# A change to a kernel

A Trainium2 kernel in raw Bass. Each change is traced through the code before it is run; then its result is given, and at the end why.

## The inputs

The reference program's inputs, by name, type and shape:

~~~text
L0_attn_u: float32 [8, 512, 128]
L0_attn_dt: float32 [64]
L0_attn_A: float32 [64]
L0_attn_Bmat: float32 [128, 64]
L0_attn_C: float32 [64, 128]
L0_attn_D: float32 [128]
L0_attn_norm_w: float32 [128]
L0_ffn_w_red: float32 [128, 16]
L0_ffn_wg: float32 [8, 16]
L0_ffn_W1: float32 [8, 128, 256]
L0_ffn_b1: float32 [8, 256]
L0_ffn_W2: float32 [8, 256, 128]
L0_ffn_b2: float32 [8, 128]
L0_c: float32 [8, 128]
L0_wmod: float32 [128, 768]
L1_attn_Wq: float32 [1024, 128]
L1_attn_Wk: float32 [1024, 128]
L1_attn_Wv: float32 [1024, 128]
L1_attn_Wlr: float32 [32, 128]
L1_attn_Wbeta: float32 [32, 128]
L1_attn_Wo: float32 [128, 1024]
L1_attn_W_in_init: float32 [1, 64, 16, 64]
L1_attn_W_out_init: float32 [1, 64, 16, 64]
L1_ffn_Wg: float32 [128, 8]
L1_ffn_W1: float32 [8, 128, 512]
L1_ffn_b1: float32 [8, 512]
L1_ffn_W2: float32 [8, 512, 128]
L1_ffn_b2: float32 [8, 128]
L1_c: float32 [8, 128]
L1_wmod: float32 [128, 768]
~~~

## The kernel

This version passes the check below. Parts that the changes do not touch are left out, as marked.

~~~python
from contextlib import ExitStack
import concourse.bass as bass
from concourse import mybir
ALU = mybir.AluOpType
ACT = mybir.ActivationFunctionType
AX_X = mybir.AxisListType.X
F32 = mybir.dt.float32
BF16 = mybir.dt.bfloat16
I32 = mybir.dt.int32
ds = bass.ds
P = 128
B, L, C = 8, 512, 128
BP = B // 2
CH = 64
NC = L // CH
T = BP * NC
TU = T - BP
W8 = NC * C
S = 64
# ... lines 20 to 23 left out
H, D = 16, 64
HP = H // 2
HD = H * D
# ... lines 27 to 51 left out
def program(nc, A):
    ctx = ExitStack()
    with ctx:
# ... lines 55 to 58 left out
        x_sb = sb("x_sb", [P, T * C])
        mod = [sb(f"mod{l}", [P, BP * 6 * C]) for l in range(2)]
        ident = sb("ident", [P, P])
        ones_f = sb("ones_f", [P, P])
        hT = sb("hT", [P, (T + 1) * P])
        w_qkv = sb("w_qkv", [P, 3 * HD])
        w_o = sb("w_o", [P, HP * C])
        small = sb("small", [P, 512])
        masks = sb("masks", [P, 4 * P], BF16)
        before, before_own, all_ones, own_ones = (masks[:, n * P:(n + 1) * P] for n in range(4))
# ... lines 69 to 76 left out
        sums, var, rstd = small[:, 0:T], small[:, 32:32 + T], small[:, 64:64 + T]
        ln_eps, rms_eps = small[:, 96:97], small[:, 97:98]
        dt2, a2, dts, decay = (small[:, 98 + n:99 + n] for n in range(4))
        dt_terms = small[:, 102:106]
        mod_cols = [small[:, 448 + 32 * l:480 + 32 * l] for l in range(2)]
        psum = ctx.enter_context(nc.psum_tensor("psum", [P, 4096], F32))
        ps = [psum[:, 1024 * i:1024 * (i + 1)] for i in (0, 2, 1, 3)]
        xc = view(0, T * C)
        xn = [[view(2048 * k + 1024 * u, W8) for u in range(2)] for k in range(2)]
        h_rows = [view(4096 + 1024 * u, W8) for u in range(2)]
        sq = view(6144, W8)
        rms, ups = ([view(7168 + 1024 * k + L * u, L) for u in range(2)] for k in range(2))
        stats = view(9216, 6 * T)
        xs = [view(9472 + 1024 * u, W8) for u in range(2)]
# ... lines 91 to 139 left out
        back1 = view(0, 2 * BP * W8)
        h_dram = [nc.dram_tensor(f"h_rows{f}", (B * L, C), F32, kind="Internal").ap() for f in range(2)]
        o_dram = nc.dram_tensor("o_rows", (TILES0 * P, C), F32, kind="Internal").ap()
        y_dram = nc.dram_tensor("y_rows", (P + 2 * B * L, C), F32, kind="Internal").ap()
        group_stats, group_mv, group_rstd, group_bias = (small[:, a:b] for a, b in ((0, 24), (24, 32), (32, 36), (36, 40)))
        qk = [view(2048 * u, 2048) for u in range(2)]
        th = [view(4096 + 1024 * u, 1024) for u in range(2)]
        vT = [view(6144 + 1024 * u, 1024) for u in range(2)]
        v_tok = [view(8192 + 1024 * u, 1024) for u in range(2)]
        p_tok, k_tok, g_tok = view(10240, 1024), view(11264, 1024), view(12288, 1024)
        oT, w_outT = view(13312, 1024), view(14336, 1024)
        zs_at, eye_at = 15360, 23488
        zs = [view(zs_at + 2048 * u, 2048) for u in range(2)]
        wd, lr = view(19456, 1024), view(20480, 1024)
        eye = view(eye_at, D)
        back = [view(21504 + 512 * u, BP * C) for u in range(2)]
        group_x, t_tok = view(22528, BP * C), view(23040, BP * 64)
        own_f, w_lb = view(23296, P), view(23424, 64)
        w_in = [view(23552 + 2048 * bp, 1024) for bp in range(BP)]
        w_out = [view(24576 + 2048 * bp, 1024) for bp in range(BP)]
# ... lines 160 to 166 stand in the diff
        wm_in = [sem(f"wm_in{l}") for l in range(2)]
        fr_measured, fr_var, fr_std, fr_rates, fr_normed, fr_normed_too, fr_turned, fr_hT = (
            [sem(f"fr_{n}{k}") for k in range(2)] for n in ("measured", "var", "std", "rates", "normed", "normed_too", "turned", "hT"))
        fr_back, fr_rows = sem("fr_back"), sem("fr_rows")
        consts_made, dve_step, pool_step = sem("consts_made"), sem("dve_step"), sem("pool_step")
        cond_tanh, cond_spread = sem("cond_tanh"), sem("cond_spread")
        mod_mm, mod_out, cols_set = sem("mod_mm"), sem("mod_out"), sem("cols_set")
        ln_scaled, h_ready = sem("ln_scaled"), sem("h_ready")
        a0_exp, a0_par, a0_sq, a0_up, a0_rms, a0_rec, a0_scaled, a0_scan, a0_spread, a0_y, a0_gates, a0_shifted, a0_added = (
            sem("a0_" + n) for n in ("exp", "par", "sq", "up", "rms", "rec", "scaled", "scan", "spread", "y", "gates", "shifted", "added"))
        a1_w, wlb_in = sem("a1_w"), sem("wlb_in")
        group_taken, group_measured, group_var, group_std, group_rated, group_normed, group_turned, group_hT, group_tok, group_tanh, group_summed, group_rates = (
            sem("group_" + n) for n in ("taken", "measured", "var", "std", "rated", "normed", "turned", "hT", "tok", "tanh", "summed", "rates"))
        own_set = sem("own_set")
        pe_z, pe_a, pe_vt, pe_kt, pe_pv, pe_pq, pe_pk, pe_pt, pe_ow, pe_wt, pe_gout, pe_y, pe_gin = (
            sem("pe_" + n) for n in ("z", "a", "vt", "kt", "pv", "pq", "pk", "pt", "ow", "wt", "gout", "y", "gin"))
        w_set, eye_set = sem("w_set"), sem("eye_set")
        z_maxed, z_added, pa_done, s_done, am_done = (sem(n) for n in ("z_maxed", "z_added", "pa_done", "s_done", "am_done"))
# ... lines 185 to 201 left out
        o_stored = [sem(f"o_stored{u}") for u in range(2)]
        back_in = [sem(f"back_in{u}") for u in range(2)]
        hot_made = sem("hot_made")
        out_sem = sem("out_sem")
        block = ctx.enter_context(nc.Block())
        def tiles(ap, i, n=NC):
            return ap[:, ds(i * (n * C), n * C)].rearrange("p (t c) -> p t c", c=C)
        def mod_of(l, bp, j):
            return mod[l][:, ds(bp * (6 * C) + j * C, C)]
        def over_tiles(ap, n=NC):
            return ap.unsqueeze(1).to_broadcast([P, n, C])
        def finish(eng, n):
            eng.drain().then_inc(phase_end, 1)
            eng.wait_ge(phase_end, 5 * n)
        def after(eng, sem, n):
            if n > 0:
                eng.wait_ge(sem, n)
        def tile_of(t):
            return t % BP * NC + t // BP
        def slot(r, j):
            return 4 * (j // 2) + 2 * r + j % 2
        def apart(eng):
            eng.sem_inc(passed, 1)
        def experts_of(eng, g):
            four = eng.value_load(t_exp_i[0:1, ds(g, 1)], min_val=0, max_val=E ** GRP - 1)
            return [((four >> (3 * t)) & (E - 1)).with_bounds(min_val=0, max_val=E - 1) for t in range(GRP)]
        @block.sync
        def _(sp):
            col = lambda v: v.rearrange("(a b) -> a b", b=1)
            row = lambda v: v.rearrange("(a b) -> a b", a=1)
            def load_x(bp):
                for be in range(2):
                    sp.dma_start(x_sb[be * CH:(be + 1) * CH, bp * W8:(bp + 1) * W8].rearrange("p (t c) -> p t c", c=C),
                                 A["L0_attn_u"][2 * bp + be].rearrange("(t p) c -> p t c", p=CH)).then_inc(x_in[bp], 16)
            load_x(0)
            for l in range(2):
                sp.dma_start(ct[:, 8 * l:8 * l + 8], A[f"L{l}_cT"]).then_inc(c_in, 16)
            for be in range(2):
                half = slice(be * S, be * S + S)
                sp.dma_start(dt2[half], col(A["L0_attn_dt"])).then_inc(dt_in, 16)
                sp.dma_start(a2[half], col(A["L0_attn_A"])).then_inc(dt_in, 16)
            sp.dma_start(wm[0], A["L0_wmod"]).then_inc(wm_in[0], 16)
# ... lines 244 to 261 left out
            wo4 = A["L1_attn_WoT"].rearrange("(j e r d) c -> e r d j c", e=2, r=2, d=D)
            for q in range(2):
                for r in range(2):
                    sp.dma_start(w_o[r * D:(r + 1) * D, q * 512:(q + 1) * 512].rearrange("d (j c) -> d j c", c=C),
                                 wo4[q ^ r, r]).then_inc(a1_w, 16)
            def load_w_in(bp):
                for be in range(2):
                    half = slice(be * 512, be * 512 + 512)
                    for r in range(2):
                        sp.dma_start(w_in[bp][r * D:(r + 1) * D, half].rearrange("d (p c) -> d p c", c=D),
                                     A["W_inT"].rearrange("(p r) d c -> r d p c", r=2)[r]).then_inc(w_set, 16)
            def load_w_out(bp):
                for be in range(2):
                    half = slice(be * 512, be * 512 + 512)
                    for r in range(2):
                        for g in range(2):
                            for q in range(2):
                                sp.dma_start(w_out[bp][q * D:(q + 1) * D, half].rearrange("d (g j r c) -> d g r j c", g=2, r=2, c=D)[:, g, r],
# ... lines 280 to 307 left out
            for n in range(2 * BP):
                r0 = P + n * NC * P
                sp.dma_start(y_dram[r0:r0 + NC * P, :].rearrange("(t p) c -> p t c", p=P),
                             hT[:, T * P:(T + 1) * P].unsqueeze(1).to_broadcast([P, NC, C])).then_inc(y_zeroed, 16)
# ... lines 312 to 324 left out
            for bp in range(BP):
                for k in range(2):
                    r0 = P + k * B * L + bp * NC * P
                    sp.dma_start(back1[:, (2 * bp + k) * W8:(2 * bp + k + 1) * W8].rearrange("p (t c) -> p t c", c=C),
                                 y_dram[r0:r0 + NC * P, :].rearrange("(t p) c -> p t c", p=P)).then_inc(y_in[bp], 16)
            for b in range(B):
                bp, be = divmod(b, 2)
                sp.wait_ge(x_final, bp + 1)
                sp.dma_start(A["out"][b].rearrange("(t p) c -> p t c", p=CH),
                             x_sb[be * CH:(be + 1) * CH, bp * W8:(bp + 1) * W8].rearrange("p (t c) -> p t c", c=C)
                             ).then_inc(out_sem, 16)
            finish(sp, 7)
            sp.wait_ge(out_sem, 16 * B)
        @block.gpsimd
        def _(pool):
            chain = Chain(pool, pool_step)
            chain.link(pool.memset(ident[:, :], 0.0))
            chain.link(pool.memset(ones_f[:, :], 1.0))
            chain.link(pool.memset(ln_eps, LN_EPS))
            chain.link(pool.memset(rms_eps, RMS_EPS))
            chain.link(pool.memset(hT[:, T * P:(T + 1) * P], 0.0))
            chain.link(pool.affine_select(out=ident[:, :], in_=ident[:, :], compare_op=ALU.not_equal, fill=1.0, base=0,
# ... lines 347 to 351 left out
            chain.link(pool.memset(before_own[0:CH, CH:P], 0.0))
            chain.link(pool.memset(own_ones[0:CH, CH:P], 0.0))
            chain.link(pool.memset(own_ones[CH:P, 0:CH], 0.0))
# ... lines 355 to 361 left out
            chain.link(pool.memset(batch_bit[0:CH], 0.0))
            chain.link(pool.memset(batch_bit[CH:P], 1.0))
# ... lines 364 to 368 left out
            for k, bp in FRONT_NORMS:
                pool.wait_ge(fr_rates[k], bp + 1)
                after(pool, fr_turned[k], bp - 1)
                for t in range(ACT_TILES, NC):
                    n = bp * NC + t
                    last = pool.tensor_scalar(xn[k][bp % 2][:, t * C:(t + 1) * C], x_sb[:, n * C:(n + 1) * C],
# ... lines 375 to 379 left out
                    pool.wait_ge(ln_scaled, bp + 1)
                    pool.tensor_tensor(tiles(xc, bp), tiles(xc, bp), over_tiles(mod_of(l, bp, j)), ALU.add).then_inc(h_ready, 1)
            def rows_of(table, n):
                return bass.IndirectOffsetOnAxis(ap=table[:, n:n + 1], axis=0)
            def gather_back(n):
                c, bp = divmod(n, BP)
                after(pool, group_taken, c - 1)
                apart(pool)
                pool.indirect_dma_start(back[c % 2][:, bp * C:(bp + 1) * C], None, o_dram[:, :], rows_of(slot_i, bp * NC + c),
                                        bounds_check=TILES0 * P - 1, oob_is_err=False).then_inc(back_in[c % 2], 16)
            finish(pool, 2)
            for u in range(2):
                pool.wait_ge(h_stored[u], 32)
            for g in range(TILES0 // GRP):
                u = g % 2
                pool.wait_ge(x_turned, g + 1)
                apart(pool)
                for t in range(GRP):
# ... lines 398 to 407 stand in the diff
                w4 = w[t % BP].rearrange("r (b p c) -> r b p c", b=2, c=D)
                d4 = wd[:, tile_of(t) * 32:tile_of(t) * 32 + 32].rearrange("r (b k p) -> r k b p", b=2, k=2)[:, k]
                pool.tensor_tensor(w4, w4, d4.unsqueeze(3).to_broadcast([P, 2, HP, D]), ALU.mult).then_inc(done, 1)
            def decay_out(t):
                pool.wait_ge(pe_ow, t + 1)
                after(pool, wout_new, t - 3)
                decay(w_out, 1, t, wout_dec)
            def decay_in(t):
                pool.wait_ge(pe_z, 2 * t + 2)
                after(pool, win_new, t - 3)
                decay(w_in, 0, t, win_dec)
            def rate(x, k, t, done):
                x3 = x.rearrange("r (h d) -> r h d", d=D)
                pool.tensor_tensor(x3, x3, lr[:, tile_of(t) * 32 + k * H:tile_of(t) * 32 + k * H + H].unsqueeze(2).to_broadcast([P, H, D]),
                                   ALU.mult).then_inc(done, 1)
            def scale_v(t):
                pool.wait_ge(vtok_out, t + 1)
                pool.wait_ge(group_rates, t // BP + 1)
# ... lines 426 to 429 left out
            def normalise_p(t, k, done):
                pool.wait_ge(z_summed, t + 1)
                if t >= TU:
                    z3 = zs[t % 2][:, 0:1024].rearrange("r (h n) -> r h n", n=CH)
                    pool.tensor_tensor(z3, z3, z_rec[t % 2][:, 0:16].unsqueeze(2).to_broadcast([P, 16, CH]), ALU.mult).then_inc(done, 1)
# ... lines 435 to 437 left out
                pool.tensor_tensor(z4, z4, r3.unsqueeze(3).to_broadcast([P, 8, 2, CH]), ALU.mult).then_inc(done, 1)
# ... lines 439 to 441 left out
            def add_y(t):
                pool.wait_ge(y_scaled, t + 1)
                x = x_sb[:, tile_of(t) * C:(tile_of(t) + 1) * C]
# ... lines 445 to 468 left out
            def fetch_rows(e):
                apart(pool)
                for t in range(2):
                    pool.indirect_dma_start(gx1[e][:, t * C:(t + 1) * C], None, h_dram[1][:, :], rows_of(ids_i, e + E * t),
                                            bounds_check=B * L - 1, oob_is_err=False).then_inc(slots_in[e % AHEAD], 16)
            def scatter_rows(e):
                pool.wait_ge(o_ready, TILES0 + 1 + e + 1)
                apart(pool)
                for t in range(2):
                    pool.indirect_dma_start(y_dram[:, :], rows_of(ids_i, e + (2 * E + E * t)), o1_st[e][:, t * C:(t + 1) * C], None,
                                            bounds_check=P + 2 * B * L - 1, oob_is_err=False).then_inc(y_scattered[e % 2], 16)
# ... lines 480 to 489 left out
            with pool.Fori(0, BP) as bp:
                pool.wait_ge(y_sum, bp + 1)
                pool.tensor_tensor(tiles(x_sb, bp), tiles(x_sb, bp), tiles(back1, bp * 2), ALU.add).then_inc(x_final, 1)
            finish(pool, 7)
        @block.scalar
        def _(act):
            act.wait_ge(c_in, 32)
            act.activation(cth, ct, ACT.Tanh, scale=0.5).then_inc(cond_tanh, 1)
            act.wait_ge(dt_in, 64)
            act.activation(dt_terms[:, 0:1], dt2, ACT.Exp, scale=-1.0).then_inc(a0_exp, 1)
            act.wait_ge(a0_par, 1)
            act.activation(decay, dt_terms[:, 3:4], ACT.Exp, scale=-1.0).then_inc(a0_exp, 1)
            act.wait_ge(consts_made, 1)
            def root(k, bp):
                a, b = bp * NC, (bp + 1) * NC
                act.wait_ge(fr_var[k], bp + 1)
                act.activation(rstd[:, a:b], var[:, a:b], ACT.Sqrt, bias=ln_eps, scale=1.0 / C).then_inc(fr_std[k], 1)
            def norm(k, bp):
                act.wait_ge(fr_rates[k], bp + 1)
                after(act, fr_turned[k], bp - 1)
                for t in range(ACT_TILES):
                    n = bp * NC + t
                    last = act.activation(xn[k][bp % 2][:, t * C:(t + 1) * C], x_sb[:, n * C:(n + 1) * C], ACT.Identity,
                                          scale=rstd[:, n:n + 1], bias=sums[:, n:n + 1])
                last.then_inc(fr_normed[k], 1)
            def columns_out(l):
                act.wait_ge(mod_mm, 1 + (2 * BP + 1) * l)
                act.activation(mod_cols[l], ps[1][:, 0:32], ACT.Copy).then_inc(mod_out, 1)
# ... lines 518 to 521 left out
            def first_hT(bp):
                act.wait_ge(cols_set, 1)
                act.wait_ge(fr_turned[0], bp + 1)
                for be in range(2):
                    b = 2 * bp + be
                    last = act.activation(hT[:, bp * W8 + be * L:bp * W8 + (be + 1) * L], ps[bp % 2][:, be * L:(be + 1) * L], ACT.Identity,
                                          scale=mod_cols[0][:, b:b + 1], bias=mod_cols[0][:, B + b:B + b + 1])
                last.then_inc(fr_hT[0], 1)
                after(act, a0_up, bp)
                for be in range(2):
                    b = 2 * bp + be
                    last = act.activation(sq[:, be * L:(be + 1) * L], ps[bp % 2][:, be * L:(be + 1) * L], ACT.Square,
                                          scale=mod_cols[0][:, b:b + 1], bias=mod_cols[0][:, B + b:B + b + 1])
                last.then_inc(a0_sq, 1)
            def rms_root(bp):
                act.wait_ge(a0_up, bp + 1)
                after(act, a0_scaled, bp - 1)
                act.activation(rms[bp % 2], ps[2][:, L:2 * L], ACT.Sqrt, bias=rms_eps, scale=1.0 / C).then_inc(a0_rms, 1)
            def spread_states(bp):
# ... lines 541 to 543 left out
                for be in range(2):
                    half = slice(be * S, be * S + S)
                    last = act.activation(xs[u][half, :].rearrange("r (t e n) -> r t e n", e=2, n=CH)[:, :, be, :],
                                          states[u][half, :].rearrange("r (t n) -> r t n", n=CH), ACT.Copy)
                last.then_inc(a0_spread, 1)
            def second_hT(bp):
                act.wait_ge(fr_turned[1], bp + 1)
                for be in range(2):
                    b = 2 * bp + be
                    last = act.activation(hT[:, bp * W8:(bp + 1) * W8].rearrange("c (t e n) -> c e t n", e=2, n=CH)[:, be],
                                          ps[0][:, be * L:(be + 1) * L].rearrange("c (t n) -> c t n", n=CH), ACT.Identity,
                                          scale=mod_cols[0][:, 2 * B + b:2 * B + b + 1], bias=mod_cols[0][:, 3 * B + b:3 * B + b + 1])
# ... lines 556 to 574 left out
            act.activation(wg_n[0:E, 0:1], wg_t[0:E, 0:1], ACT.Sqrt).then_inc(gw, 1)
# ... lines 576 to 612 left out
            def normalise():
                act.wait_ge(fr_var[0], BP + 1)
                act.activation(rstd, var, ACT.Sqrt, bias=ln_eps, scale=1.0 / C).then_inc(fr_std[0], 1)
                act.wait_ge(fr_rates[0], BP + 1)
                with act.Fori(0, BP) as bp:
                    for t in range(ACT_TILES):
                        last = act.activation(xc[:, ds(bp * W8 + t * C, C)], x_sb[:, ds(bp * W8 + t * C, C)], ACT.Identity,
                                              scale=rstd[:, ds(bp * NC + t, 1)], bias=sums[:, ds(bp * NC + t, 1)])
                    last.then_inc(fr_normed[0], 1)
            def out_of_turn():
                with act.Fori(0, 2) as i:
                    for u in range(2):
                        bp = i * 2 + u
                        act.wait_ge(fr_turned[0], bp + (BP + 1))
                        act.activation(hT[:, ds(bp * W8, W8)], ps[u][:, :], ACT.Copy).then_inc(fr_hT[0], 1)
            with act.Fori(0, TILES0 // GRP // 2) as i:
                for u in range(2):
                    act.wait_ge(hb_ready, i * (2 * GRP) + (u + 1) * GRP)
                    act.activation(hb, hb, ACT.Gelu).then_inc(hg_ready, 1)
                    act.wait_ge(hg_turned, i * 2 + u + 1)
                    act.activation(hgT, ps[2], ACT.Copy).then_inc(hgT_ready, 1)
            finish(act, 3)
            def group_root(c):
                act.wait_ge(group_var, c + 1)
                after(act, group_normed, c)
# ... lines 638 to 651 stand in the diff
                    last = act.activation(hT[:, at:at + CH], ps[1][:, 512 + b * CH:512 + (b + 1) * CH], ACT.Identity,
                                          scale=mod_cols[1][:, b:b + 1], bias=mod_cols[1][:, B + b:B + b + 1])
                last.then_inc(group_hT, 1)
            def group_tanh_of(c):
                act.wait_ge(group_tok, c + 1)
                after(act, group_summed, c)
                act.activation(t_tok, ps[1 if c else 0][:, 512:768], ACT.Tanh, scale=0.5).then_inc(group_tanh, 1)
            def v_out(t):
                act.wait_ge(pe_pv, t + 1)
                after(act, pe_a, t - 1)
                act.activation(vT[t % 2], ps[0], ACT.Copy).then_inc(vT_out, 1)
            def v_tok_out(t):
                act.wait_ge(pe_vt, t + 1)
                after(act, pe_gout, t - 1)
                act.activation(by_pairs(v_tok[t % 2]), by_halves(ps[1]), ACT.Copy).then_inc(vtok_out, 1)
            def q_tanh(t):
                act.wait_ge(pe_pq, t + 1)
                after(act, silu_q, t)
                act.activation(th[0], ps[1], ACT.Tanh, scale=0.5).then_inc(tanh_q, 1)
            def k_tanh(t):
                act.wait_ge(pe_pk, t + 1)
                after(act, silu_k, t)
                act.activation(th[1], ps[3], ACT.Tanh, scale=0.5).then_inc(tanh_k, 1)
            def exponentials(t, jh):
                z = zs[t % 2][:, jh * 1024:(jh + 1) * 1024]
                act.wait_ge(z_centered, 2 * t + jh + 1)
                act.activation(z, z, ACT.Exp, scale=0.5).then_inc(z_exp, 1 if t < TU else 2)
            def p_tok_out(t):
                act.wait_ge(pe_pt, t + 1)
                after(act, g_done, t)
                after(act, pe_gout, t)
                act.activation(by_pairs(p_tok), by_halves(ps[3]), ACT.Copy).then_inc(ptok_out, 1)
            def k_tok_out(t):
                act.wait_ge(pe_kt, t + 1)
                after(act, pe_gin, t)
                act.activation(by_pairs(k_tok), by_halves(ps[2]), ACT.Copy).then_inc(ktok_out, 1)
            def by_pairs(x):
                return x.rearrange("r (p k d) -> r k p d", k=2, d=D)
            def by_halves(x):
                return x.rearrange("r (k p d) -> r k p d", k=2, d=D)
            def w_outT_out(t):
                act.wait_ge(pe_wt, t + 1)
                after(act, pe_a, t)
                act.activation(w_outT, ps[2], ACT.Copy).then_inc(woutT_out, 1)
            def oT_of(t):
# ... lines 697 to 706 stand in the diff
                if i % 4 == 0 and i // 4 + 1 < NC:
                    group_hT_out(i // 4 + 1)
                if i % 4 == 1 and i // 4 + 1 < NC - 1:
                    group_tanh_of(i // 4 + 1)
                if 0 <= i < TU:
                    v_out(i)
                if 0 <= i < T:
                    exponentials(i, 0)
                if 0 <= i + 1 < T:
                    q_tanh(i + 1)
                if i == -1:
                    group_tanh_of(0)
                if 0 <= i - 1 < TU:
                    k_tok_out(i - 1)
                if 0 <= i < TU:
                    exponentials(i, 1)
                if 0 <= i + 1 < TU:
                    k_tanh(i + 1)
# ... lines 725 to 732 left out
                if i % 4 == 3 and i // 4 + 2 < NC:
                    group_norm(i // 4 + 2)
# ... lines 735 to 742 left out
            for e in range(E):
                act.wait_ge(h_mm, e + (TILES0 + 1))
                for j in range(4):
                    last = act.activation(hg1[e % 2][:, j * 256:(j + 1) * 256], ps[1 + e % 2][:, j * 256:(j + 1) * 256],
                                          ACT.Gelu_apprx_tanh, bias=b1t[:, e * 4 + j:e * 4 + j + 1])
                last.then_inc(hg_ready, 1)
            finish(act, 6)
            for bp in range(BP):
                act.wait_ge(y_in[bp], 32)
                for t in range(NC):
                    at = (2 * bp + 1) * W8 + t * C
                    last = act.activation(back1[:, at:at + C], back1[:, at:at + C], ACT.Copy,
                                          scale=wk[:, T + bp * NC + t:T + bp * NC + t + 1])
# ... lines 756 to 758 left out
        def _(dve):
            chain = Chain(dve, dve_step)
            def measure(k, bp):
# ... lines 762 to 766 left out
                for n in range(a, b):
                    last = dve.bn_stats(stats[:, 6 * n:6 * n + 6], x_sb[:, n * C:(n + 1) * C])
# ... lines 769 to 802 left out
            def add_d(bp):
                dve.wait_ge(fr_normed[0], bp + 1)
                dve.wait_ge(fr_normed_too[0], bp + 1)
                dve.tensor_tensor(tiles(x_sb, bp), tiles(x_sb, bp), over_tiles(d_gated[bp]), ALU.add).then_inc(a0_shifted, 1)
            def add_y0(bp):
                dve.wait_ge(a0_y, bp + 1)
                dve.wait_ge(a0_shifted, bp + 1)
                dve.tensor_tensor(tiles(x_sb, bp), tiles(x_sb, bp), ps[3][:, :].rearrange("p (t c) -> p t c", c=C), ALU.add
# ... lines 811 to 814 left out
            for l in range(2):
                dve.tensor_scalar(st[l].rearrange("k (b n) -> k b n", n=CH),
                                  cth[:, 8 * l:8 * l + 8].unsqueeze(2).to_broadcast([P, B, CH]), 0.5, None, ALU.mult
# ... lines 818 to 825 left out
            plus = mod_cols[0].rearrange("c (k s b) -> c k s b", k=2, s=2)[:, :, 0, :]
# ... lines 827 to 945 left out
            plus = mod_cols[1].rearrange("c (k s b) -> c k s b", k=2, s=2)[:, :, 0, :]
# ... lines 947 to 961 left out
                dve.wait_ge(o_mm, g * GRP + GRP)
                for t, e in enumerate(of):
                    dve.tensor_tensor(o_st[u][:, t * C:(t + 1) * C], ps[3][:, t * C:(t + 1) * C], b2a[:, ds(e * C, C)],
                                      ALU.add).then_inc(o_ready, 1)
            def rows_out(g):
                dve.wait_ge(x_turned, g + 3)
                dve.tensor_copy(xg, ps[0][:, 0:GRP * C]).then_inc(xg_ready, 1)
            last = TILES0 // GRP - 1
            dve.sem_inc(o_ready, 1)
            rows_out(0)
            add_bias1(0)
            rows_out(1)
            with dve.Fori(0, (last - 1) // 2) as i:
                for g, u, n in ((i * 2 + 1, 0, i), (i * 2 + 2, 1, i)):
                    add_bias1(g)
                    rows_out(g + 1)
                    add_bias2(g - 1, u, n)
            add_bias1(last)
# ... lines 980 to 985 stand in the diff
                of_tiles = score.rearrange("p (b t) -> p b t", t=NC)[:, :, c].unsqueeze(2).to_broadcast([P, BP, C])
                gates = mod[0][:, :].rearrange("p (b j c) -> p b j c", j=6, c=C)[:, :, GB, :]
                dve.wait_ge(back_in[c % 2], c // 2 * 64 + 64)
                chain.link(dve.tensor_tensor(b3, b3, of_tiles, ALU.mult))
                chain.link(dve.tensor_tensor(b3, b3, gates, ALU.mult))
                dve.tensor_tensor(x4[:, :, c, :], x4[:, :, c, :], b3, ALU.add).then_inc(group_taken, 1)
            def group_measure(c):
                dve.wait_ge(group_taken, c + 1)
                for bp in range(BP):
                    t = bp * NC + c
                    last = dve.bn_stats(group_stats[:, bp * 6:(bp + 1) * 6], x_sb[:, t * C:(t + 1) * C])
                last.then_inc(group_measured, 1)
                dve.wait_ge(group_measured, c + 1)
                for bp in range(BP):
                    last = dve.bn_aggr(group_mv[:, 2 * bp:2 * bp + 2], group_stats[:, bp * 6:(bp + 1) * 6])
                last.then_inc(group_var, 1)
            def group_rate(c):
                dve.wait_ge(group_std, c + 1)
                chain.link(dve.reciprocal(group_rstd, group_rstd))
                mv = group_mv.rearrange("p (b k) -> p b k", k=2)
                dve.scalar_tensor_tensor(group_bias, mv[:, :, 0], -1.0, group_rstd, ALU.mult, ALU.mult).then_inc(group_rated, 1)
            def group_rates_out(c):
                dve.wait_ge(group_summed, c + 1)
                sums_of = ps[1 if c else 0]
                dve.tensor_scalar(wd.rearrange("r (b t g) -> r b t g", b=BP, t=NC)[:, :, c, :],
                                  sums_of[:, 768:896].rearrange("r (b g) -> r b g", b=BP), BASE_WD * 0.5 / CH, BASE_WD * 0.5, ALU.mult, ALU.add)
                for k in range(2):
                    f = BASE_LR * (0.25, 0.5)[k]
                    last = dve.tensor_scalar(lr.rearrange("r (b t k h) -> r b t k h", b=BP, t=NC, k=2)[:, :, c, k, :],
                                             sums_of[:, 512:640].rearrange("r (b k h) -> r b k h", b=BP, k=2)[:, :, k, :],
                                             f / CH, f, ALU.mult, ALU.add)
                last.then_inc(group_rates, 1)
            h3 = lambda ap: ap.rearrange("r (h d) -> r h d", d=D)
# ... lines 1019 to 1030 left out
            def centre(t, jh):
# ... lines 1032 to 1034 left out
                dve.tensor_tensor(h3(zs[t % 2][:, jh * 1024:(jh + 1) * 1024]), h3(ps[2 + jh]),
                                  z_max[:, 16 * jh:16 * jh + 16].unsqueeze(2).to_broadcast([P, 16, CH]), ALU.subtract
# ... lines 1037 to 1052 left out
            def mean(t):
                dve.wait_ge(pa_done, t + 1)
                dve.tensor_reduce(s_sum, h3(g_tok), AX_X, ALU.add).then_inc(s_done, 1)
            def difference(t):
                dve.wait_ge(s_done, t + 1)
                dve.tensor_tensor(h3(g_tok), h3(ps[0]), s_sum.unsqueeze(2).to_broadcast([P, H, D]), ALU.subtract).then_inc(am_done, 1)
# ... lines 1059 to 1130 left out
            def layer_norm(l, j):
                with dve.Fori(0, BP) as bp:
                    for t in range(NC):
                        last = dve.bn_stats(stats[:, ds(bp * (NC * 6) + t * 6, 6)], x_sb[:, ds(bp * W8 + t * C, C)])
# ... lines 1135 to 1137 left out
                with dve.Fori(0, BP) as bp:
                    chain.enter(bp, 1)
                    for t in range(ACT_TILES, NC):
                        last = dve.tensor_scalar(xc[:, ds(bp * W8 + t * C, C)], x_sb[:, ds(bp * W8 + t * C, C)],
# ... lines 1142 to 1223 left out
            chain.link(dve.tensor_scalar(off3, in3, float(B * L), -float(B * L), ALU.is_ge, ALU.mult))
# ... lines 1225 to 1245 left out
            for bp in range(BP):
                dve.wait_ge(y_in[bp], 32)
                b3 = [back1[:, (2 * bp + k) * W8:(2 * bp + k + 1) * W8].rearrange("p (t c) -> p t c", c=C) for k in range(2)]
# ... lines 1249 to 1256 left out
        def _(pe):
            def rows_half(r):
                return slice(r * CH, r * CH + CH)
            def columns(l):
                pe.wait_ge(wm_in[l], 16)
                pe.wait_ge(cond_spread, l + 1)
                for k, j in enumerate((CA, SA, CB, SB)):
                    mm = pe.matmul(ps[1][:, k * B:(k + 1) * B], wm[l][:, j * C:(j + 1) * C],
                                   st[l].rearrange("k (b n) -> k b n", n=CH)[:, :, 0], start=True, stop=True)
# ... lines 1266 to 1271 left out
            def turn_rows(k, bp, out):
                pe.wait_ge(fr_normed[k], bp + 1)
                pe.wait_ge(fr_normed_too[k], bp + 1)
                for t in range(NC):
                    for be in range(2):
                        mm = pe.transpose(out[:, be * L + t * CH:be * L + (t + 1) * CH], xn[k][bp % 2][rows_half(be), t * C:(t + 1) * C],
                                          ident[rows_half(be), rows_half(be)])
                mm.then_inc(fr_turned[k], 1)
            def up_and_squares(bp):
# ... lines 1281 to 1283 left out
                for be in range(2):
                    pe.matmul(ps[2][be * S:(be + 1) * S, 0:L], nb, hT[:, bp * W8 + be * L:bp * W8 + (be + 1) * L], start=True, stop=True)
# ... lines 1286 to 1294 left out
            def back_and_gate(bp):
                pe.wait_ge(fr_hT[1], bp + 1)
                for t in range(NC):
                    at = (bp * NC + t) * P
                    for r in range(2):
                        mm = pe.transpose(ps[1][:, r * L + t * CH:r * L + (t + 1) * CH], hT[rows_half(r), at:at + P],
                                          ident[rows_half(r), rows_half(r)])
                mm.then_inc(fr_back, 1)
                for t in range(bp * NC, (bp + 1) * NC):
                    mm = pe.matmul(ps[2][:, L + t * E:L + (t + 1) * E], hT[:, t * P:(t + 1) * P], w_gate, start=True, stop=True)
# ... lines 1305 to 1321 left out
            pe.transpose(ps[3][0:16, 0:E], wg_n[0:E, :], ident[0:E, 0:E]).then_inc(gw, 1)
# ... lines 1323 to 1354 left out
            def turn(bp):
# ... lines 1356 to 1358 left out
                for t in range(NC):
                    mm = pe.transpose(ps[bp % 2][:, t * P:(t + 1) * P], xc[:, bp * W8 + t * C:bp * W8 + (t + 1) * C], ident[:, :])
                mm.then_inc(fr_turned[0], 1)
            def turn_and_gate(w):
                for bp in range(BP + 1):
                    if bp < BP:
                        turn(bp)
                    if bp:
                        pe.wait_ge(fr_hT[0], BP + bp)
                        for t in range((bp - 1) * NC, bp * NC):
                            mm = pe.matmul(ps[2][:, t * E:(t + 1) * E], hT[:, t * P:(t + 1) * P], w, start=True, stop=True)
# ... lines 1370 to 1390 left out
            def turn_x(g, u, n):
                pe.wait_ge(gathered[u], n * (16 * GRP) + 16 * GRP)
                for t in range(GRP):
                    mm = pe.transpose(ps[0][:, t * P:(t + 1) * P], gx[u][:, t * C:(t + 1) * C], ident[:, :])
# ... lines 1395 to 1401 left out
            def turn_hidden(g):
                pe.wait_ge(hg_ready, g + 1)
                for t in range(2 * GRP):
                    mm = pe.transpose(ps[2][:, t * P:(t + 1) * P], hb[:, t * P:(t + 1) * P], ident[:, :])
# ... lines 1406 to 1411 left out
                    for j in range(2):
                        mm = pe.matmul(ps[3][:, t * C:(t + 1) * C], hgT[:, (2 * t + j) * P:(2 * t + j + 1) * P],
                                       w2a[:, ds(e * F0 + j * C, C)], start=(j == 0), stop=(j == 1))
                    mm.then_inc(o_mm, 1)
            last = TILES0 // GRP - 1
            turn_x(0, 0, 0)
            first_product(0)
            turn_x(1, 1, 0)
            turn_hidden(0)
            with pe.Fori(0, (last - 1) // 2) as i:
                for g, u, n in ((i * 2 + 1, 0, i + 1), (i * 2 + 2, 1, i + 1)):
                    first_product(g)
                    turn_x(g + 1, u, n)
                    second_product(g - 1)
                    turn_hidden(g)
            first_product(last)
            second_product(last - 1)
            turn_hidden(last)
# ... lines 1430 to 1441 stand in the diff
                mm.then_inc(group_tok, 1)
            def group_sum(c):
                pe.wait_ge(group_tanh, c + 1)
                t3 = t_tok.rearrange("r (b g) -> r b g", b=BP)
                out = ps[1 if c else 0]
                pe.matmul(out[:, 512:640].rearrange("r (b g) -> r b g", b=BP), own_f, t3[:, :, 0:32], start=True, stop=True)
                for x in range(2):
                    for be in range(2):
                        mm = pe.matmul(out[half(x), 768:896].rearrange("r (b e g) -> r b e g", b=BP, e=2)[:, :, be, :],
                                       own_f[:, be * CH:(be + 1) * CH], t3[:, :, 32 + 16 * x:48 + 16 * x], start=True, stop=True)
                mm.then_inc(group_summed, 1)
            def project(t, j, bank, done):
                at = tile_of(t) * P
                for p in range(HP):
                    mm = pe.matmul(ps[bank][:, p * P:(p + 1) * P], w_qkv[:, j * HD + p * P:j * HD + (p + 1) * P], hT[:, at:at + P],
                                   start=True, stop=True)
                mm.then_inc(done, 1)
            def half(q):
                return slice(q * D, q * D + D)
            def col(*at):
# ... lines 1462 to 1464 left out
                return slice(n * D, n * D + D)
# ... lines 1466 to 1477 left out
            def turn_halves(out, of, at):
                for n in range(HP):
                    for r in range(2):
                        mm = pe.transpose(out[:, col((r, 2), (n, HP))], of[half(r), at(n):at(n) + P], eye[half(r), :])
                return mm
            def states_turn(t):
                for j in range(4):
                    for be in range(2):
                        for q in range(2):
                            at = (be * 8 + 2 * j) * D
                            mm = pe.transpose(ps[2][:, col((q, 2), (j, 4), (be, 2))], w_out[t % BP][half(q), at:at + P], eye[half(q), :])
                mm.then_inc(pe_wt, 1)
            def states_q(t):
                for j, e, be, r, q, p, s in pairs(range(4)):
                    at = s * 256 + be * D if t < TU else (4 * r + j) * 128 + be * D
                    mm = pe.matmul(ps[0][half(r), col((q, 2), (j, 4), (be, 2))], w_out[t % BP][half(q), col((be, 2), (j, 4), (r, 2))],
                                   zs[t % 2][half(q), at:at + D], start=True, stop=True)
# ... lines 1495 to 1528 left out
                                   w_outT[half(r), col((q, 2), (j, 4), (be, 2))], start=True, stop=True)
                mm.then_inc(pe_a, 1)
            def logits_of(t, jh):
                after(pe, win_new, t - 3)
                x4 = qk[t % 2].rearrange("r (k p b n) -> r k p b n", k=2, p=HP, b=2)
                for j, e, be, r, q, p, s in pairs((2 * jh, 2 * jh + 1)):
                    out = ps[2 + jh].rearrange("r (s k b n) -> r s k b n", s=4, k=2, b=2)[half(q), s % 4, :, be, :]
                    mm = pe.matmul(out, w_in[t % BP][half(r), col((be, 2), (p, HP))], x4[half(r), :, p, be, :], start=True, stop=True)
                mm.then_inc(pe_z, 1)
            def last_logits(t):
                after(pe, win_new, t - 3)
                for j, e, be, r, q, p, s in pairs(range(4)):
                    at = p * P + be * D
                    mm = pe.matmul(ps[2][half(q), col((r, 2), (j, 4), (be, 2))], w_in[t % BP][half(r), col((be, 2), (p, HP))],
                                   qk[t % 2][half(r), at:at + D], start=True, stop=True)
                mm.then_inc(pe_z, 2)
            pe.wait_ge(a1_w, 16 * 7)
            pe.wait_ge(w_set, 16 * 80)
# ... lines 1547 to 1553 stand in the diff
                    after(pe, vtok_out, min(i - 1, TU))
                    if i > TU + 1:
                        pe.wait_ge(silu_q, min(i, T))
                        pe.wait_ge(wout_new, min(i - 3, TU))
                        pe.wait_ge(y_scaled, i - 3)
                    y_of(i - 3)
                c = i // 4 + 1 if i % 4 and i // 4 + 1 < NC else 0
                if c and i < 3:
                    pe.wait_ge(silu_q, i)
                    after(pe, vtok_out, i - 1)
                if c and i % 4 == 1:
                    group_turn(c)
                if c and c < NC - 1 and i % 4 == 2:
                    group_tokens(c)
                if c and c < NC - 1 and i % 4 == 3:
                    group_sum(c)
                if 1 <= i <= TU:
                    after(pe, group_rates, 1 if i == 1 else 0)
                    after(pe, vT_out, i - 1 if i == 2 else 0)
                    after(pe, am_done, i - 2)
                    project(i - 1, 2, 0, pe_pv)
                if i < T:
                    after(pe, silu_q, i if i == 1 else 0)
# ... lines 1577 to 1590 stand in the diff
                    else:
                        pe.wait_ge(am_done, i - 2)
                    grad_in(i - 3)
                if 2 <= i < TU + 2:
                    pe.wait_ge(z_centered, 2 * i - 1)
                    k_turn(i - 2)
                if i < TU:
# ... lines 1598 to 1603 stand in the diff
                        pe.wait_ge(ktok_out, i - 1)
                    after(pe, wout_new, i - 5)
                    if i < TU + 2:
                        states_turn(i - 2)
                    pe.wait_ge(pq_norm, i - 1)
                    after(pe, vT_out, i if i == 2 else 0)
                    after(pe, win_new, min(i - 2, TU))
                    if i > TU + 2:
                        pe.wait_ge(oT_out, i - 2)
                    states_q(i - 2)
                if 3 <= i < TU + 3:
                    pe.wait_ge(silu_q, i + 1)
                    grad_out(i - 3)
                if 2 <= i < TU + 2:
                    if i < TU:
                        pe.wait_ge(silu_k, i + 1)
                    elif i == TU:
                        pe.wait_ge(z_centered, 2 * TU)
# ... lines 1622 to 1660 left out
            def turn_slots(e):
                pe.wait_ge(slots_in[e % AHEAD], e // AHEAD * 32 + 32)
                for t in range(2):
                    mm = pe.transpose(ps[0][:, t * P:(t + 1) * P], gx1[e][:, t * C:(t + 1) * C], ident[:, :])
# ... lines 1665 to 1713 left out
def kernel(**inputs):
# ... lines 1715 to 1721 left out
    A["out"] = nc.dram_tensor("out_x", (B, L, C), F32, kind="ExternalOutput").ap()
# ... lines 1723 to 1725 left out
~~~

## The check

Each version is built for the chip and then run in the instruction-level simulator with its race detector on. The run must end, and the outputs must be finite and agree with the reference within bounds. A version can fail by a data race, a semaphore race, a deadlock, NaN or inf, wrong values, a read of memory that it has not written, or a refusal by the build. The simulator fills memory that was never written with NaN and refuses most reads of bytes that still belong to an earlier tile.

## Change 1, to the kernel above

~~~diff
--- before.py
+++ after.py
@@ -160,7 +160,7 @@
         y_gated = small[:, 128:256]
         z_max = small[:, 256:288]
         z_sum, z_rec = ([small[:, 288 + 64 * k + 32 * u:320 + 64 * k + 32 * u] for u in range(2)] for k in range(2))
-        s_sum = small[:, 416:432]
+        s_sum, junk = small[:, 416:432], small[:, 432:433]
         phase_end, passed = sem("phase_end"), sem("passed")
         x_in = [sem(f"x_in{bp}") for bp in range(BP)]
         c_in, dt_in, a0_in = sem("c_in"), sem("dt_in"), sem("a0_in")
@@ -398,10 +398,7 @@
                     pool.indirect_dma_start(gx[u][:, t * C:(t + 1) * C], None, h_dram[0][:, :], rows_of(ids_i, g * GRP + t),
                                             bounds_check=B * L - 1, oob_is_err=False).then_inc(gathered[u], 16)
             finish(pool, 3)
-            pool.tensor_copy(eye[0:D, :], ident[0:D, 0:D])
-            pool.tensor_copy(eye[D:P, :], ident[D:P, D:P]).then_inc(eye_set, 1)
-            pool.wait_ge(eye_set, 1)
-            for n in range(12):
+            for n in range(3 * BP):
                 gather_back(n)
             pool.wait_ge(w_set, 16 * 80)
             def decay(w, k, t, done):
@@ -638,14 +635,14 @@
                 act.activation(group_rstd, group_mv.rearrange("p (b k) -> p b k", k=2)[:, :, 1], ACT.Sqrt, bias=ln_eps).then_inc(group_std, 1)
             def group_norm(c):
                 act.wait_ge(group_rated, c + 1)
-                after(act, group_turned, c)
+                act.wait_ge(group_turned, c - 1 + BP)
                 for bp in range(BP):
                     t = bp * NC + c
                     last = act.activation(group_x[:, bp * C:(bp + 1) * C], x_sb[:, t * C:(t + 1) * C], ACT.Identity,
                                           scale=group_rstd[:, bp:bp + 1], bias=group_bias[:, bp:bp + 1])
                 last.then_inc(group_normed, 1)
             def group_hT_out(c):
-                act.wait_ge(group_turned, c + 1)
+                act.wait_ge(group_turned, c + BP)
                 for b in range(B):
                     bp, be = divmod(b, 2)
                     at = (bp * NC + c) * P + be * CH
@@ -697,10 +694,31 @@
                 act.wait_ge(pe_ow, t + 1)
                 after(act, pe_y, t)
                 act.activation(oT, ps[0], ACT.Copy).then_inc(oT_out, 1)
+            def first_norm(bp):
+                return act.activation(group_x[:, bp * C:(bp + 1) * C], x_sb[:, bp * W8:bp * W8 + C], ACT.Identity,
+                                      scale=group_rstd[:, bp:bp + 1], bias=group_bias[:, bp:bp + 1])
+            def first_hT_of(bp):
+                for be in range(2):
+                    b = 2 * bp + be
+                    last = act.activation(hT[:, bp * W8 + be * CH:bp * W8 + (be + 1) * CH], ps[2][:, b * CH:(b + 1) * CH], ACT.Identity,
+                                          scale=mod_cols[1][:, b:b + 1], bias=mod_cols[1][:, B + b:B + b + 1])
+                return last
+            act.activation(junk, ln_eps, ACT.Sqrt)
             group_root(0)
-            group_norm(0)
+            act.wait_ge(group_rated, 1)
+            first_norm(0).then_inc(group_normed, 1)
+            first_norm(1).then_inc(group_normed, 1)
+            act.wait_ge(group_turned, 1)
+            first_hT_of(0).then_inc(group_hT, 1)
+            first_norm(2).then_inc(group_normed, 1)
+            first_norm(3).then_inc(group_normed, 1)
+            act.wait_ge(group_turned, 2)
+            first_hT_of(1)
             group_root(1)
-            group_hT_out(0)
+            act.wait_ge(group_turned, 3)
+            first_hT_of(2)
+            act.wait_ge(group_turned, 4)
+            first_hT_of(3).then_inc(group_hT, 1)
             for i in range(-1, T + 1):
                 if 0 <= i - 1 < TU:
                     v_tok_out(i - 1)
@@ -980,6 +998,8 @@
             add_bias2(last - 1, 0, last // 2)
             add_bias2(last, 1, last // 2)
             finish(dve, 3)
+            dve.tensor_copy(eye[0:D, :], ident[0:D, 0:D])
+            dve.tensor_copy(eye[D:P, :], ident[D:P, D:P]).then_inc(eye_set, 1)
             x4 = x_sb[:, :].rearrange("p (b t c) -> p b t c", b=BP, t=NC)
             def group_take(c):
                 b3 = back[c % 2].rearrange("p (b c) -> p b c", c=C)
@@ -1430,12 +1450,12 @@
             second_product(last)
             finish(pe, 3)
             def group_turn(c):
-                pe.wait_ge(group_normed, c + 1)
+                pe.wait_ge(group_normed, c + BP)
                 for bp in range(BP):
                     mm = pe.transpose(ps[1][:, 512 + bp * P:512 + (bp + 1) * P], group_x[:, bp * C:(bp + 1) * C], ident[:, :])
                 mm.then_inc(group_turned, 1)
             def group_tokens(c):
-                pe.wait_ge(group_hT, c + 1)
+                pe.wait_ge(group_hT, c + 2)
                 for bp in range(BP):
                     at = (bp * NC + c) * P
                     mm = pe.matmul(ps[1 if c else 0][:, 512 + bp * 64:512 + (bp + 1) * 64], hT[:, at:at + P], w_lb, start=True, stop=True)
@@ -1547,7 +1567,11 @@
             pe.wait_ge(eye_set, 1)
             pe.wait_ge(wlb_in, 32)
             pe.wait_ge(own_set, 1)
-            group_turn(0)
+            def first_turn(bp):
+                return pe.transpose(ps[2][:, bp * P:(bp + 1) * P], group_x[:, bp * C:(bp + 1) * C], ident[:, :])
+            for bp in range(2):
+                pe.wait_ge(group_normed, bp + 1)
+                first_turn(bp).then_inc(group_turned, 1)
             pe.wait_ge(group_hT, 1)
             for i in range(T + 3):
                 if i >= 3:
@@ -1577,14 +1601,17 @@
                     after(pe, vtok_out, i - 1 if i == 2 else 0)
                     after(pe, y_scaled, i - 2)
                     if c and i % 4 == 1:
-                        pe.wait_ge(group_hT, c + 1)
+                        pe.wait_ge(group_hT, c + 2)
                     if c and c < NC - 1 and i % 4 == 2:
                         pe.wait_ge(group_tanh, c + 1)
                     if c and c < NC - 1 and i % 4 == 3:
                         pe.wait_ge(group_rates, c + 1)
                     project(i, 0, 1, pe_pq)
                 if i == 0:
-                    group_tokens(0)
+                    pe.wait_ge(group_normed, 3)
+                    first_turn(2).then_inc(group_turned, 1)
+                    pe.wait_ge(group_normed, 4)
+                    first_turn(3).then_inc(group_turned, 1)
                 if 3 <= i < TU + 3:
                     if i <= TU:
                         pe.wait_ge(vT_out, i)
@@ -1598,6 +1625,7 @@
                     after(pe, z_centered, 2 * i)
                     project(i, 1, 3, pe_pk)
                 if i == 0:
+                    group_tokens(0)
                     group_sum(0)
                 if 2 <= i < T + 2:
                     if i < TU + 2:
~~~

### Trace

1. Hunks in order.
- `junk` = small column 432 is new.
- The pool loses the `eye` copies and its `eye_set` wait; `range(12)` becomes `range(3 * BP)`.
- `group_norm` and `group_hT_out` have new counts on `group_turned`.
- Act: `first_norm`, `first_hT_of`, a Sqrt into `junk`, and group 0 split over bp. Touches group_x, group_rstd, group_bias, hT, ps[2], `group_normed`, `group_turned`, `group_hT`.
- DVE takes over the two `eye` copies.
- PE: `group_turn` and `group_tokens` have new counts.
- PE: `group_turn(0)` is replaced by four `first_turn` calls into ps[2], two before the loop and two inside i == 0.
- PE: the in-loop `group_hT` wait becomes c + 2, and `group_tokens(0)` moves behind `project(i, 1, 3, pe_pk)`.

2. `junk`. z_rec ends at 288 + 64 + 32 + 32 = 416, s_sum covers 416:432 and mod_cols starts at 448. Column 432 is clear of all printed names. `ln_eps` was written by a pool memset before earlier `finish` barriers. Input and output are both [P, 1], which ScalarE may read and write. The value is never read. Closed.

3. `eye` on DVE. Are there two writers, or an unordered reader? The pool copies are gone. The DVE copies come after `finish(dve, 3)`, read ident[0:64, 0:64] and ident[64:128, 64:128], and write columns 23488 to 23552. The neighbours w_lb (23424 to 23488) and w_in (from 23552) do not overlap. VectorE may do SBUF to SBUF copies. The last copy increments `eye_set`, which PE waits for with `pe.wait_ge(eye_set, 1)`. The first copy carries no increment but precedes it on a FIFO engine, as the bn_stats loops with `last.then_inc` do. The pool's removed wait only guarded its own copies; the gathers write back at 21504 to 22528, clear of `eye`. 3 * BP = 12, so the count is unchanged.

4. Counts. `group_normed`: four increments for group 0, then one for each c ≥ 1, so 4 + c after group c. `group_turn(c)` waits c + 4: 5 for c = 1, 8 for c = 4, 11 for c = 7. `group_turned`: four, then 4 + c. `group_norm(1)` waits 4, so group_x is free; `group_hT_out(1)` waits 5; c = 7 waits 11. `group_hT`: 1 after `first_hT_of(0)`, 2 after `first_hT_of(3)`, then 2 + c. `group_tokens(0)` waits 2, and `group_tokens(1)` and the in-loop wait take 3. These agree.

5. Another user of `group_normed` was not altered: `after(act, group_normed, c)` in `group_root(c)`. For c = 1 it now passes once `first_norm(0)` is done. `first_norm(2)` and `first_norm(3)` read group_rstd, and `group_root(1)` overwrites it. The intervening wait is `group_turned` ≥ 2, which proves only norms 0 and 1. So this same-engine write after read has only act's queue order left. ScalarE is strict FIFO, and the reads come first. The Trainium skill's measured stale case is read after write, not this direction, so the weakened wait is a suspicion, not a certainty. DVE's later writes of group_rstd and group_bias wait for `group_std` ≥ 2, set when `group_root(1)` completes, after the norms in FIFO order.

6. Does hT arrive in time? `tile_of(0)` = 0, so `project(0, 0, 1, pe_pq)` reads hT[:, 0:128]. `first_hT_of(0)` wrote [0:64] and [64:128] and set `group_hT` to 1, which PE waits for before the loop. `project(0, 1, 3, pe_pk)` reads the same columns. At i = 1, `tile_of(1)` = 8 is bp 1; PE passed `group_hT` ≥ 2 in `group_tokens(0)`. Closed.

7. Can the handshake hang? Act issues norms 0 and 1; PE turns 0 and 1; act reads 0 and issues norms 2 and 3. PE then projects tile 0 and turns 2 and 3. Act waits for turned 2, runs `group_root(1)` (needs `group_var` 2 from DVE), then waits for turned 3 and 4. Nothing PE does before `group_tokens(0)` waits on `group_root(1)`. The DVE issue order is left out, but the old act order also had `group_root(1)` before hT of group 0. No cycle shows.

8. PSUM placement of the new transposes. `ps = [... for i in (0, 2, 1, 3)]` makes ps[2] psum columns 1024 to 2047. A bank is 512 fp32 values, so ps[2][:, 0:512] is exactly bank 2. `first_turn(bp)` writes ps[2][:, bp * 128:(bp + 1) * 128]: 0:128, 128:256, 256:384, 384:512. All four lie in bank 2, on all 128 partitions. `first_hT_of(bp)` reads ps[2][:, b * 64:(b + 1) * 64], again bank 2 and all quadrants.

9. Is act's read of bp 0 ordered against PE's write of bp 1? PE: `pe.wait_ge(group_normed, 1)`, turn 0, `group_turned` = 1, `pe.wait_ge(group_normed, 2)`, turn 1. Act: norms 0 and 1 (normed 1, 2), `act.wait_ge(group_turned, 1)`, then `first_hT_of(0)`. Turn 1 needs only normed 2, which act raises before its read. The read needs only turned 1, raised before turn 1. Neither waits for the other, so ScalarE can read columns 0:128 of bank 2 while TensorE writes columns 128:256 of it.

10. Does disjointness of columns save it? The Trainium skill's PSUM page says no: TensorE write against ScalarE read in one bank × quadrant raises `PSUM_COLLISION` even at disjoint columns, with readers getting wrong data. It asks for semaphore guards by bank × quadrant.

11. The other pairs. Turn 2 waits for normed 3, issued after `first_hT_of(0)` on act's FIFO, so it is ordered behind that read. But `first_hT_of(1)` waits only for turned 2, and turns 2 and 3 wait only for normed 3 and 4, raised before that read; they are unordered too. `first_hT_of(2)` waits for turned 3 and turn 3 only for normed 4: also unordered. Only `first_hT_of(3)`, behind turned 4, follows all the transposes.

12. Comparison with the removed form: `group_turn(0)` finished all four transposes before its single increment, and `group_hT_out` read only then, so its bank had one engine at a time. `group_turn(c)` for c ≥ 1 keeps that. The bank-sharing pipeline exists only in the new lines.

13. Weighing. Counts, operands, `eye` and progress hold. Met first is the unordered pair of PE turn 1 and act's `first_hT_of(0)` on bank 2; no semaphore orders it on any schedule, and two similar pairs follow. Step 5's weakened wait on group_rstd comes second, and points to the same class. The bytes themselves are guarded by turned 1 to 4, so a checker blind to banks and to same-engine order would let it through. The forecast is a data race reported as a PSUM bank conflict.

Verdict before the run: it fails with a data race (chance of passing: 24 in 100).

### Result

The version failed with a data race.

~~~text
PsumBankConflict: PSUM bank conflict (core 0): Activation READ(psum) and the earlier PE WRITE(psum) both use PSUM bank 2, partitions 0-31, and nothing orders them: the earlier instruction is PE instruction #574 and engine Activation is only synchronized with PE instructions through #573.
Prior Instruction I-6891 :  PE Matmult wait:S[group_normed]>=2 out=[dt.float32@psum_set+1152:[[4096, 128], [1, 128]]] in=[dt.float32@ident_set:[[128, 128], [1, 128]], dt.float32@arena_set+22656:[[31744, 128], [1, 128]]] start_tensor_calc=True stop_tensor_calc=True is_transpose=True tile_size=(128, 128) tile_position=(0, 0)  update:S[group_turned]++1
Current Instruction I-1614 : ACT Activation wait:S[group_turned]>=1 out=[dt.float32@hT_set:[[4224, 128], [1, 64]]] in=[dt.float32@psum_set+1024:[[4096, 128], [1, 64]], dt.float32@small_set+488:[[512, 128], [1, 1]], dt.float32@small_set+480:[[512, 128], [1, 1]], 0] func=ActivationFunctionType.Identity 
~~~

## Trying a fix

Step 9: I-6891 is turn 1, at psum 1152 after group_normed 2; I-1614 is first_hT_of(0), at psum 1024 after group_turned 1. Step 11's pairs share the fault. Separate banks order-free preserve the overlap; waiting would remove it. Step 5's count in group_root also needs shifting.

~~~diff
--- before.py
+++ after.py
@@ -632,5 +632,5 @@
             def group_root(c):
                 act.wait_ge(group_var, c + 1)
-                after(act, group_normed, c)
+                after(act, group_normed, c - 1 + BP if c else 0)
                 act.activation(group_rstd, group_mv.rearrange("p (b k) -> p b k", k=2)[:, :, 1], ACT.Sqrt, bias=ln_eps).then_inc(group_std, 1)
             def group_norm(c):
@@ -701,5 +701,6 @@
                 for be in range(2):
                     b = 2 * bp + be
-                    last = act.activation(hT[:, bp * W8 + be * CH:bp * W8 + (be + 1) * CH], ps[2][:, b * CH:(b + 1) * CH], ACT.Identity,
+                    at = bp % 2 * 512 + be * CH
+                    last = act.activation(hT[:, bp * W8 + be * CH:bp * W8 + (be + 1) * CH], ps[2 - bp // 2 * 2][:, at:at + CH], ACT.Identity,
                                           scale=mod_cols[1][:, b:b + 1], bias=mod_cols[1][:, B + b:B + b + 1])
                 return last
@@ -1569,5 +1570,6 @@
             pe.wait_ge(own_set, 1)
             def first_turn(bp):
-                return pe.transpose(ps[2][:, bp * P:(bp + 1) * P], group_x[:, bp * C:(bp + 1) * C], ident[:, :])
+                at = bp % 2 * 512
+                return pe.transpose(ps[2 - bp // 2 * 2][:, at:at + P], group_x[:, bp * C:(bp + 1) * C], ident[:, :])
             for bp in range(2):
                 pe.wait_ge(group_normed, bp + 1)
~~~

Turns 0 to 3 now use banks 2, 3, 0 and 1, so no read shares a bank with an unordered turn. Projections of tile 0 at i == 0 use banks 4 to 7; group_tokens(0) reuses bank 1 only after group_hT 2. group_root(1) waits for norm 4, already issued, so no cycle appears. The new risk is a left-out early user of ps[0], or a second fault hidden behind the first; both look unlikely. Chance of passing: 85 in 100.

The patched version passed the check.

The run confirms that banks 2, 3, 0 and 1 end the reported conflict. The waits between the turns and the reads are unchanged, which keeps the overlap, so the patch cures the fault and gives up nothing of the change. The new count in `group_root` passed with it, but no run tested that hunk alone, so its need is not proven. That no left-out line uses `ps[0]` early was a guess, and the patched version was not run on a chip.

## Why change 1 failed

The PSUM page of the Trainium skill decides the case: software must order the accesses of two engines by bank × quadrant, even at disjoint columns. Before the change, one `group_turned` increment after all four transposes protected the bank.

A chip is exposed too. The skill page gives `PSUM_COLLISION` and mostly wrong data for colliding reads, whenever the accesses overlap in time (not run).

The trace in hindsight. Steps 8 to 10 decided it. Step 13 is false in "two similar pairs follow". Step 11's own facts give three: `first_hT_of(1)` with turn 2 and with turn 3, and `first_hT_of(2)` with turn 3. The failing run settles the pair of step 9 only; those three were not reported. Step 5's weakened `after(act, group_normed, c)` is absent from the patched version, which waits for 4 at c = 1. Whether it would fail alone was not run. Step 7 rested partly on the left-out DVE issue order.

To carry over. When one completion count over several PSUM transposes is split so that another engine can read early, map every output to its 2 KiB bank. Check that each early read is ordered with all writes still to come in that bank and quadrant, not only with its own columns.
